# A change to a kernel

A Trainium2 kernel in Tile for eight cores. Each change is traced through the code before it is run; then its result is given, and at the end why.

## The inputs

From the reference program:

~~~python
kernel_name = 'mk_conv_preact_d2_conv_nchw8_71512b'
_drawn_inputs = setup_float32
def setup_float32(seed: int = 0):
    np.random.seed(seed)
    _w = jnp.asarray
    def _rec_inputs():
        import jax
        import jax.numpy as jnp
        _gk = jax.random.key(0)
        x = -9.629e-05 + 1 * jax.random.normal(jax.random.fold_in(_gk, 1), (8, 8, 1024, 1024), jnp.float32)
        return x
    x = _rec_inputs()
    def _L0_conv_setup():
        import jax, jax.numpy as jnp
        import numpy as np
        import math
        B, C_IN, C_OUT = (32, 8, 8)
        H, W = (1024, 1024)
        KH, KW = (3, 3)
        STRIDE = 1
        PAD = 1
        key = jax.random.key(0)
        k1, k2, k3 = jax.random.split(key, 3)
        stdv = math.sqrt(1.0 / (C_IN * KH * KW))
        x = jax.random.normal(k1, (B, C_IN, H, W), dtype=jnp.float32)
        weight = jax.random.uniform(k2, (C_OUT, C_IN, KH, KW), dtype=jnp.float32, minval=-stdv, maxval=stdv)
        bias = jax.random.uniform(k3, (C_OUT,), dtype=jnp.float32, minval=-stdv, maxval=stdv)
        return {'input': x, 'weight': weight, 'bias': bias}
    _L0_conv_all = _L0_conv_setup()
    _L0_conv_in = {k: v for k, v in _L0_conv_all.items() if k in ('weight', 'bias', )}
    del _L0_conv_all
    def _L1_conv_setup():
        import jax, jax.numpy as jnp
        import numpy as np
        key = jax.random.key(0)
        k1, k2, k3 = jax.random.split(key, 3)
        x = jax.random.normal(k1, (16, 8, 1024, 1024), dtype=jnp.float32)
        weight = jax.random.normal(k2, (8, 8, 3, 3), dtype=jnp.float32) * 0.1
        bias = jax.random.normal(k3, (8,), dtype=jnp.float32) * 0.1
        return {'x': x, 'weight': weight, 'bias': bias}
    _L1_conv_all = _L1_conv_setup()
    _L1_conv_in = {k: v for k, v in _L1_conv_all.items() if k in ('weight', 'bias', )}
    del _L1_conv_all
    return {
        "x": x,
        "L0_conv_weight": _L0_conv_in["weight"],
        "L0_conv_bias": _L0_conv_in["bias"],
        "L1_conv_weight": _L1_conv_in["weight"],
        "L1_conv_bias": _L1_conv_in["bias"],
    }
def setup_float32(seed=0):
    import zlib
    import numpy as np
    out = dict(_drawn_inputs(seed))
    spreads = {}
    factors = {}
    for name, (base, spread) in spreads.items():
        noise = np.random.default_rng([zlib.crc32(name.encode()), seed]).standard_normal(out[name].shape)
        drawn = base * np.exp(spread * noise) if base else spread * noise
        out[name] = jnp.asarray(drawn.astype(out[name].dtype))
    for name, factor in factors.items():
        out[name] = (out[name] * factor).astype(out[name].dtype)
    return out
def setup_inputs():
    return {k: jnp.asarray(v).astype(jnp.bfloat16) for k, v in setup_float32(0).items()}
~~~

## The kernel

This version passes the check below.

~~~python
import numpy as np
import concourse.bass as bass
from concourse import mybir
from concourse.expressions import smax, smin
from concourse.libnrt import PhysicalAddress, get_dma_mask_from_physical, logical_to_physical_core_id
BF = mybir.dt.bfloat16
F32 = mybir.dt.float32
A = mybir.ActivationFunctionType
ALU = mybir.AluOpType
ET = mybir.EngineType
AX = mybir.AxisListType
NIMG = 8
C = 1024
CP = 1026
RING = 3
NORM = float(2 * 1024 * 1024)
SIZES = [(1, 1, 2, 2, 2), (2, 2, 2, 2)] + [(2, 2, 2, 2, 2)] * 6
NSTEP = sum(map(len, SIZES))
PHYS = [[logical_to_physical_core_id(lg, nid, trn_type="TRN2") for lg in range(128)] for nid in range(2)]
GROUPS = [list(range(8))]
class Geo:
    def __init__(self, rows, nb, col):
        self.rows, self.nb, self.col = rows, nb, col
        self.off = 136 if rows == 146 else 116
        self.own = 8 if rows == 146 else 4
        self.order = list(range(4, nb)) + list(range(4))
        self.groups = [(16 * g, 16, self.pieces(16 * g, 16)) for g in range(3, rows // 16)]
        if rows % 16:
            self.groups.append((rows // 16 * 16, 4, self.pieces(rows // 16 * 16, 4)))
        self.groups += [(16 * g, 16, self.pieces(16 * g, 16)) for g in range(3)]
        pos = {b: k for k, b in enumerate(self.order)}
        self.ready = [max(pos[b] for b, *_ in ps) for _, _, ps in self.groups]
    def steps(self, sizes):
        out, at = [], 0
        for n in sizes:
            out.append((max(self.ready[at:at + n]), self.groups[at:at + n]))
            at += n
        return out
    def pieces(self, r0, n):
        out, r = [], r0
        while r < r0 + n:
            last = r >= 12 * (self.nb - 1)
            b = self.nb - 1 if last else r // 12
            j = r - self.off if last else r % 12
            k = min(12 - j, r0 + n - r)
            out.append((b, j, k, r - r0))
            r += k
        return out
G8 = Geo(128, 11, 24)
G7 = Geo(146, 13, 0)
ACTPOS = (1, 3, 5, 8)
def geo(i):
    return G8 if i < 2 else G7
def input_shard_spec():
    return {}
def _tables():
    p = np.arange(128)
    row, ch = p // 8, p % 8
    grp = ch // 2
    onehot = (grp[:, None] == np.arange(4)[None, :]).astype(np.float32)
    core = np.zeros((8, 128, 56), np.float32)
    def own(idx, lo, up):
        j = row - idx
        return ((j >= lo) & (j < up)).astype(np.float32)[:, None] * onehot
    for pid in range(8):
        for g, w, last in ((G7, pid - 1, 6), (G8, pid, 7)):
            o = g.col
            m = np.ones((128, 4), np.float32)
            if w == 0:
                m[row < 2, 0] = 0
                m[row < 1, 2] = 0
            if w == last:
                m[row >= 14, 1] = 0
                m[row == 13, 3] = 0
            core[pid, :, o:o + 4] = m
            core[pid, :, o + 4:o + 8] = 1 - m
            if w < 0:
                continue
            hi = 12 if g is G8 or w == last else 10
            core[pid, :, o + 8:o + 12] = own(2, 0, 12) * ((g.nb - 1) * 1024 / NORM)
            core[pid, :, o + 12:o + 16] = own(2, g.own, hi) * (1024 / NORM)
            core[pid, :, o + 16:o + 20] = own(1, 0, 12) / NORM
            core[pid, :, o + 20:o + 24] = own(1, g.own, hi) / NORM
        core[pid, :, 48:52] = own(2, 0, 12) / NORM
        core[pid, :, 52:56] = own(2, 0, 12) * ((G8.nb - 1 - len(ACTPOS)) * 1024 / NORM)
    mask = np.zeros((128, 3, 14), np.float32)
    ident = np.zeros((128, 3, 112), np.float32)
    for kh in range(3):
        for o in range(14):
            mask[row - o == kh, kh, o] = 1
    for o in range(14):
        for c in range(8):
            ident[(row == o + 1) & (ch == c), 1, o * 8 + c] = 1
    shared = np.concatenate([mask.reshape(128, -1), ident.reshape(128, -1)], 1)
    sel = np.zeros((4, 128), np.float32)
    sel[grp, p] = 1
    rep = np.zeros((8, 128), np.float32)
    rep[ch, p] = 1
    return core, shared, sel, rep
def kernel(tc, ins, outs):
    nc = tc.nc
    x, out = ins["x"], outs[0]
    core_np, shared_np, sel_np, rep_np = _tables()
    bf = np.dtype(mybir.dt.np(BF))
    d_core = nc.inline_tensor(core_np, name="d_core")
    d_shared = nc.inline_tensor(shared_np.astype(bf), name="d_shared")
    d_sel = nc.inline_tensor(sel_np, name="d_sel")
    d_rep = nc.inline_tensor(rep_np.astype(bf), name="d_rep")
    pid = nc.sync.partition_id()
    base7 = nc.sync.snap(smax(pid - 1, 0) * 146)
    base8 = nc.sync.snap(pid * 128)
    from contextlib import ExitStack
    with ExitStack() as es:
        pool = es.enter_context(tc.sbuf_pool(name="big", bufs=1))
        small = es.enter_context(tc.sbuf_pool(name="small", bufs=2))
        psum = es.enter_context(tc.psum_pool(name="psum", bufs=3))
        psmall = es.enter_context(tc.psum_pool(name="psmall", bufs=2))
        es.enter_context(tc.manual_schedule(engines={ET.Pool, ET.SP, ET.PE, ET.Activation, ET.DVE}))
        X = [pool.tile([128, 13, CP], BF, name=f"x{q}") for q in range(2)]
        Y = [pool.tile([112, 13, CP], BF, name=f"y{q}") for q in range(2)]
        L = [pool.tile([128, 2, 7, CP], BF, name=f"land{q}") for q in range(RING)]
        core = pool.tile([128, 56], F32, name="core")
        shared = pool.tile([128, 42 + 336], BF, name="shared")
        sel = pool.tile([4, 128], F32, name="sel")
        rep = pool.tile([8, 128], BF, name="rep")
        wc = [pool.tile([8, 73], BF, name=f"wc{q}") for q in range(2)]
        T = [pool.tile([128, 3, 112], BF, name="T0"), pool.tile([128, 3, 96], BF, name="T1")]
        rs_ = [pool.tile([128, 73], F32, name=f"rs{q}") for q in range(2)]
        eps = pool.tile([128, 1], F32, name="eps")
        junk = pool.tile([128, C], BF, name="junk")
        junk2 = pool.tile([128, C], BF, name="junk2")
        zero = pool.tile([128, 512], BF, name="zero")
        recv = {n: [pool.tile([4, 8, 2 * n], F32, name=f"recv{n}{q}") for q in range(2)] for n in (1, 2)}
        dummy = pool.tile([128, 1], F32, name="dummy")
        nc.vector.memset(eps[:], 1e-5)
        nc.vector.memset(zero[:], 0.0)
        nc.scalar.activation(dummy[:], eps[:], A.Sqrt)
        def weights(eng, q, nm):
            with nc.allow_non_contiguous_dma(reason="tiny weights"):
                eng.dma_start(out=wc[q][:, 0:72].rearrange("i (k o) -> i k o", o=8), in_=ins[f"{nm}_conv_weight"][:].rearrange("o i kh kw -> i (kh kw) o"))
                eng.dma_start(out=wc[q][:, 72:73], in_=ins[f"{nm}_conv_bias"][:].unsqueeze(1))
        nc.scalar.dma_start(out=rep[:], in_=d_rep[:])
        weights(nc.scalar, 0, "L0")
        nc.scalar.dma_start(out=shared[:], in_=d_shared[:])
        weights(nc.gpsimd, 1, "L1")
        nc.gpsimd.dma_start(out=core[:], in_=d_core[bass.ds(nc.gpsimd.partition_id(), 1)].rearrange("a p f -> (a p) f"))
        nc.gpsimd.dma_start(out=sel[:], in_=d_sel[:])
        def load(i):
            g = geo(i)
            base = base8 if g is G8 else base7
            xt = X[i % 2]
            xv = x[i].rearrange("c r w -> r c w")
            def go():
                for b in g.order:
                    if b == 0:
                        nc.sync.dma_start(out=xt[16:128, 0, 1:1025], in_=xv[bass.ds(base, 14)])
                        nc.sync.dma_start(out=xt[0:16, 0, 1:1025], in_=xv[bass.ds(smax(base - 2, 0), 2)])
                    elif b == g.nb - 1:
                        nc.sync.dma_start(out=xt[0:112, b, 1:1025], in_=xv[bass.ds(base + (g.off - 2), 14)])
                        nc.sync.dma_start(out=xt[112:128, b, 1:1025], in_=xv[bass.ds(smin(base + (g.off + 12), 1022), 2)])
                    else:
                        nc.sync.dma_start(out=xt[:, b, 1:1025], in_=xv[bass.ds(base + (12 * b - 2), 16)])
            if i < 2:
                go()
            else:
                with tc.If(pid > 0):
                    go()
        load(0)
        load(1)
        masks = shared[:, 0:42].rearrange("p (k o) -> p k o", k=3)
        ident = shared[:, 42:378].rearrange("p (k m) -> p k m", k=3)
        def warm(n):
            ps = psum.tile([128, C], F32, name="ps", tag="conv")
            for _ in range(n):
                nc.tensor.matmul(ps[:, 0:512], lhsT=zero[:, 0:128], rhs=zero[:], start=True, stop=True)
        def spread(q):
            r = psmall.tile([128, 128], F32, name="r", tag="ps")
            nc.tensor.matmul(r[:, 0:73], lhsT=rep[:], rhs=wc[q][:], start=True, stop=True)
            nc.scalar.activation(rs_[q][:], r[:, 0:73], A.Identity)
        def build(q):
            no = 14 if q == 0 else 12
            t = T[q][:].rearrange("p k (o c) -> p k o c", c=8)
            tmp = small.tile([128, 3, no * 8], BF, name="tmp", tag="tmp", bufs=1)
            tv = tmp[:].rearrange("p k (o c) -> p k o c", c=8)
            for kh in range(3):
                mb = masks[:, kh, 0:no].unsqueeze(2).to_broadcast([128, no, 8])
                for kw in range(3):
                    rb = rs_[q][:, kh * 24 + kw * 8:kh * 24 + kw * 8 + 8].unsqueeze(1).to_broadcast([128, no, 8])
                    nc.gpsimd.tensor_tensor((t if kh == 0 else tv)[:, kw], mb, rb, ALU.mult)
                if kh:
                    nc.gpsimd.tensor_tensor(T[q][:], T[q][:], tmp[:], ALU.add)
        def bn_new():
            return small.tile([128, 13, 2, 6], F32, name="bn", tag="bn", bufs=2)
        def bn_block(i, bn, b, slot=None):
            for h in range(2):
                nc.vector.bn_stats(bn[:, b if slot is None else slot, h, :], X[i % 2][:, b, 1 + 512 * h:513 + 512 * h])
        def bn_end(i, bn):
            nb = geo(i).nb
            ag = small.tile([128, 2, 2], F32, name="ag", tag="ag")
            nc.vector.bn_aggr(ag[:, 0, :], bn[:, 0:nb - 1].rearrange("p a b s -> p (a b s)"))
            nc.vector.bn_aggr(ag[:, 1, :], bn[:, nb - 1].rearrange("p b s -> p (b s)"))
            sq = small.tile([128, 2], F32, name="sq", tag="sq")
            nc.vector.tensor_tensor(sq[:], ag[:, :, 0], ag[:, :, 0], ALU.mult)
            nc.vector.tensor_tensor(ag[:, :, 1], ag[:, :, 1], sq[:], ALU.add)
            o = geo(i).col
            return [(ag[:, 0, :], o + 8), (ag[:, 1, :], o + 12)]
        nx = [0]
        def means(pr, mine, at, parts):
            k = parts[0][0].shape[0]
            for j, (ap, o) in enumerate(parts):
                nc.tensor.matmul(pr[0:4, 64:66], lhsT=core[0:k, o:o + 4], rhs=ap, start=j == 0, stop=j == len(parts) - 1)
            nc.vector.tensor_copy(mine[:, at:at + 2], pr[0:4, 64:66])
        def means_y(pr, mine, i, acc):
            g = geo(i)
            nb = g.nb
            prv = pr[0:4, 0:2 * nb].rearrange("p (b s) -> p b s", s=2)
            nc.tensor.matmul(prv[:, 0:nb - 1], lhsT=core[0:112, g.col + 16:g.col + 20], rhs=acc[:, 0:nb - 1, :], start=True, stop=True)
            nc.tensor.matmul(prv[:, nb - 1], lhsT=core[0:112, g.col + 20:g.col + 24], rhs=acc[:, nb - 1, :], start=True, stop=True)
            nc.vector.tensor_reduce(out=mine[:, 0:2], in_=prv.rearrange("p b s -> p s b"), axis=AX.X, op=ALU.add)
        def exchange(y=None, x=None):
            pr = psmall.tile([128, 128], F32, name="pr", tag="ps")
            n = (y is not None) + (x is not None)
            mine = small.tile([4, 2 * n], F32, name="mine", tag=f"mine{n}")
            if y is not None:
                means_y(pr, mine, *y)
            if x is not None:
                means(pr, mine, 2 * n - 2, x)
            rv = recv[n][nx[0] % 2]
            nx[0] += 1
            with tc.collective(replica_groups=GROUPS, shared_outs=[rv[:]], sems=1, stream="st") as cc:
                inc = cc.remote_dma_broadcast_einops(rv[:], mine[:], remote_sem=cc.sems[0], repeat="R p f -> S p R f")
                cc.wait_inc(cc.sems[0], inc, acquire=[rv[:]])
            return [rv[:, :, 2 * j:2 * j + 2] for j in range(n)]
        def prep(i, rv, q):
            g = geo(i)
            kk, mm = (128, 112) if q == 0 else (112, 96)
            pb = psmall.tile([128, 128], F32, name="pb", tag="ps")
            nc.tensor.matmul(pb[:, 0:16].rearrange("p (r s) -> p r s", s=2), lhsT=sel[:], rhs=rv, start=True, stop=True)
            dst = (X if q == 0 else Y)[i % 2]
            st = small.tile([128, 8], F32, name="st", tag="st", bufs=4)
            nc.vector.tensor_reduce(out=st[:, 0:2], in_=pb[:, 0:16].rearrange("p (r s) -> p s r", s=2), axis=AX.X, op=ALU.add)
            nc.vector.scalar_tensor_tensor(out=st[:, 2:3], in0=st[:, 0:1], scalar=st[:, 0:1], in1=st[:, 1:2], op0=ALU.mult, op1=ALU.subtract)
            nc.vector.tensor_scalar(st[:, 2:3], st[:, 2:3], -1.0, 0.0, ALU.mult, ALU.max)
            nc.scalar.activation(st[:, 3:4], st[:, 2:3], A.Sqrt, bias=eps[:])
            hl = small.tile([128, 2], BF, name="hl", tag="hl", bufs=4)
            nc.vector.tensor_copy(hl[:, 0:1], st[:, 0:1])
            nc.vector.tensor_copy(dst[0:kk, 0:g.nb, 0:CP:CP - 1], hl[0:kk, 0:1].unsqueeze(2).to_broadcast([kk, g.nb, 2]))
            nc.vector.tensor_tensor(hl[:, 1:2], st[:, 0:1], hl[:, 0:1], ALU.subtract)
            nc.vector.reciprocal(st[:, 4:5], st[:, 3:4])
            w = small.tile([128, 3, 112], BF, name="w", tag="w", bufs=4)
            for kw in range(3):
                nc.vector.scalar_tensor_tensor(out=w[0:kk, kw, 0:mm], in0=T[q][0:kk, kw], scalar=st[0:kk, 4:5], in1=ident[0:kk, kw, 0:mm], op0=ALU.mult, op1=ALU.add)
            nc.vector.tensor_tensor(st[:, 5:6], rs_[q][:, 72:73], st[:, 0:1], ALU.add)
            nc.vector.tensor_scalar(st[:, 6:8], core[:, g.col + 4 + 2 * q:g.col + 6 + 2 * q], hl[:, 0:1], None, ALU.mult)
            return dict(i=i, q=q, w=w, st=st, hl=hl, pb=pb, c=None)
        def prep_tail(P):
            i, q, w, st, hl, pb = P["i"], P["q"], P["w"], P["st"], P["hl"], P["pb"]
            g = geo(i)
            kk, mm = (128, 112) if q == 0 else (112, 96)
            dst = (X if q == 0 else Y)[i % 2]
            for j in range(6):
                kw, s = j // 2, j % 2
                nc.tensor.matmul(pb[0:mm, 32:33], lhsT=w[0:kk, kw, 0:mm], rhs=hl[0:kk, s:s + 1], start=j == 0, stop=j == 5)
            c = small.tile([112, 1], F32, name="c", tag="c", bufs=4)
            nc.vector.tensor_tensor(c[0:mm], st[0:mm, 5:6], pb[0:mm, 32:33], ALU.subtract)
            lo, up = (0, 16) if q == 0 else (0, 8)
            l = g.nb - 1
            m = g.col + 2 * q
            nc.vector.tensor_scalar(dst[lo:up, 0, :], dst[lo:up, 0, :], core[lo:up, m:m + 1], st[lo:up, 6:7], ALU.mult, ALU.add)
            nc.vector.tensor_scalar(dst[96:kk, l, :], dst[96:kk, l, :], core[96:kk, m + 1:m + 2], st[96:kk, 7:8], ALU.mult, ALU.add)
            P["c"] = c
        def conv(P, b):
            i, q, w = P["i"], P["q"], P["w"]
            src = (X if q == 0 else Y)[i % 2]
            kk, mm = (128, 112) if q == 0 else (112, 96)
            ps = psum.tile([128, C], F32, name="ps", tag="conv")
            for kw in range(3):
                for h in range(2):
                    nc.tensor.matmul(ps[0:mm, h * 512:h * 512 + 512], lhsT=w[0:kk, kw, 0:mm], rhs=src[0:kk, b, h * 512 + kw:h * 512 + kw + 512], start=kw == 0, stop=kw == 2)
            if P["c"] is None:
                prep_tail(P)
            return ps
        def c0blk(P, acc, b):
            ps = conv(P, b)
            yb = Y[P["i"] % 2][:, b, 1:1025]
            nc.scalar.activation(yb, ps[0:112], A.Identity, bias=P["c"][:], accum_out=acc[:, b, 0:1])
            nc.vector.scalar_tensor_tensor(out=junk[0:112], in0=yb, scalar=1.0, in1=yb, op0=ALU.mult, op1=ALU.mult, accum_out=acc[:, b, 1:2])
        def c1blk(P, b):
            ps = conv(P, b)
            nc.scalar.activation(Y[P["i"] % 2][0:96, b, 1:1025], ps[0:96], A.Identity, bias=P["c"][0:96])
        ns = [0]
        pending = []
        def arrivals(root, ph):
            return sum(bin(get_dma_mask_from_physical(ph[root + s], ph[root])).count("1") for s in range(1, 8))
        def stores(i, grps, land):
            g = geo(i)
            ov = out[i].rearrange("c r w -> r c w")
            with tc.If(pid == 0):
                for h, (r0, n, _) in enumerate(grps):
                    if n == 16:
                        for s in range(7):
                            first = (s + 1 if g is G8 else s) * g.rows + r0
                            nc.sync.dma_start(out=ov[first:first + 16], in_=land[:, h, s, 1:1025])
                    else:
                        for r in range(2):
                            rows = out[i][:, r0 + r:r0 + r + 6 * 146 + 1:146].rearrange("c s w -> s c w")
                            nc.sync.dma_start(out=rows, in_=land[56 * r:56 * r + 56, h, 0, 1:1025])
                        nc.sync.dma_start(out=ov[1022:1024], in_=land[112:128, h, 0, 1:1025])
        sent = []
        def moves(i, grps, r):
            out_ = []
            for h, (_, n, pieces) in enumerate(grps):
                if n == 16:
                    out_ += [(b, j, c, 8 * d, h, r - 1) for b, j, c, d in pieces]
                else:
                    ((b, j, _, _),) = pieces
                    out_ += [(b, j + q, 1, 56 * q + 8 * (r - 1), h, 0) for q in range(2)]
                    if r == 7:
                        out_.append((b, j + 2, 2, 112, h, 0))
            return out_
        def sources(i, grps, r):
            return [Y[i % 2][8 * j:8 * (j + c), b] for b, j, c, *_ in moves(i, grps, r)]
        def step(i, grps, lag):
            k = ns[0]
            ns[0] += 1
            land = L[k % RING]
            yt = Y[i % 2]
            with tc.collective(replica_groups=GROUPS, shared_outs=[land[:]], sems=3, stream=f"s{k % 3}") as cc:
                pending.append((cc, i, grps, land))
                due = [pending.pop(0) for _ in range(len(pending) - lag)]
                sent.append((cc, i, grps))
                read = sent[:-1] if k < NSTEP - 1 else sent[:]
                del sent[:len(read)]
                for arm in tc.SwitchCoreId([ET.Pool], n=256):
                    ph = PHYS[arm.node_id_4 & 1]
                    r = arm.logical % 8
                    root = arm.logical - r
                    tgt = PhysicalAddress.from_phys(ph[root])
                    if r == 0:
                        cc.wait_entry_barrier(synchronizes=[])
                        for c2, _, g2, l2 in due:
                            c2.wait_inc(c2.sems[0], arrivals(root, ph), acquire=[l2[:, 0:len(g2)]])
                    else:
                        m = get_dma_mask_from_physical(arm.pa.phys, tgt.phys)
                        own = 1 if r <= 3 else 2
                        def announce(c2, i2, g2):
                            c2.wait_inc(c2.sems[own], bin(m).count("1"), acquire_for_writing=sources(i2, g2, r), block_collective=k >= NSTEP - 4)
                        for one in read:
                            if one[0] is not cc:
                                announce(*one)
                        pcs = [([src], [bass.Dst(land[p:p + 8 * c, h, t], rid=tgt.rid, pnc=tgt.pnc, write_sem=cc.sems[0].sem)])
                               for src, (_, _, c, p, h, t) in zip(sources(i, grps, r), moves(i, grps, r))]
                        cc.remote_dma_fused([bass.RemoteDMATransfer(dma_engine_mask=m, pieces=pcs)], local_sem=cc.sems[own])
                        for one in read:
                            if one[0] is cc:
                                announce(*one)
            if geo(i) is G8:
                ov = out[i].rearrange("c r w -> r c w")
                with tc.If(pid == 0):
                    for r0, _, pieces in grps:
                        for b, j, c, d in pieces:
                            nc.sync.dma_start(out=ov[r0 + d:r0 + d + c], in_=yt[8 * j:8 * (j + c), b, 1:1025])
            for _, i2, g2, l2 in due:
                stores(i2, g2, l2)
        spread(0)
        warm(16)
        spread(1)
        build(0)
        g = geo(0)
        dv = [b for k, b in enumerate(g.order) if k not in ACTPOS and b != g.nb - 1]
        bn = bn_new()
        accx = small.tile([128, 2, len(ACTPOS)], F32, name="accx", tag="accx", bufs=1)
        for k, b in enumerate(g.order):
            if k in ACTPOS:
                j = ACTPOS.index(k)
                xb = X[0][:, b, 1:1025]
                nc.scalar.activation(junk2[:], xb, A.Identity, accum_out=accx[:, 0, j:j + 1])
                nc.scalar.activation(junk2[:], xb, A.Square, accum_out=accx[:, 1, j:j + 1])
            else:
                bn_block(0, bn, b, dv.index(b) if b in dv else None)
        warm(12)
        ag = small.tile([128, 3, 2], F32, name="ag0", tag="ag0", bufs=1)
        nc.vector.bn_aggr(ag[:, 0, :], bn[:, 0:len(dv)].rearrange("p a b s -> p (a b s)"))
        nc.vector.bn_aggr(ag[:, 1, :], bn[:, g.nb - 1].rearrange("p b s -> p (b s)"))
        nc.vector.tensor_reduce(out=ag[:, 2, :], in_=accx[:], axis=AX.X, op=ALU.add)
        sq = small.tile([128, 2], F32, name="sq", tag="sq")
        nc.vector.tensor_tensor(sq[:], ag[:, 0:2, 0], ag[:, 0:2, 0], ALU.mult)
        nc.vector.tensor_tensor(ag[:, 0:2, 1], ag[:, 0:2, 1], sq[:], ALU.add)
        (rv,) = exchange(x=[(ag[:, 0, :], 52), (ag[:, 1, :], g.col + 12), (ag[:, 2, :], 48)])
        bn1 = bn_new()
        o1 = list(geo(1).order)
        bn_block(1, bn1, o1.pop(0))
        warm(3)
        P0 = prep(0, rv, 0)
        warm(4)
        build(1)
        for q in range(2):
            nc.gpsimd.memset(X[q][:, G8.nb:13, :], 0.0)
        acc = small.tile([112, 13, 2], F32, name="acc", tag="acc")
        for k, b in enumerate(g.order):
            c0blk(P0, acc, b)
            if k in (1, 3, 5):
                bn_block(1, bn1, o1.pop(0))
        load(2)
        warm(8)
        (rv,) = exchange(y=(0, acc))
        bn_block(1, bn1, o1.pop(0))
        warm(5)
        P1 = prep(0, rv, 1)
        warm(6)
        for i in range(NIMG):
            g = geo(i)
            todo = g.steps(SIZES[i])
            done = [0]
            def c1(n):
                for _ in range(n):
                    if done[0] == g.nb:
                        return
                    c1blk(P1, g.order[done[0]])
                    while todo and todo[0][0] <= done[0]:
                        step(i, todo.pop(0)[1], 0 if ns[0] < 2 or ns[0] == NSTEP - 1 else 1)
                    done[0] += 1
            if i == 0:
                c1(4)
                for b in o1:
                    bn_block(1, bn1, b)
                (rv,) = exchange(x=bn_end(1, bn1))
                c1(2)
                P0 = prep(1, rv, 0)
            if i + 1 == NIMG:
                c1(99)
                break
            acc = small.tile([112, 13, 2], F32, name="acc", tag="acc")
            gn = geo(i + 1)
            ahead = i + 2 < NIMG
            left = list(geo(i + 2).order) if ahead else []
            bnx = bn_new() if ahead else None
            n1, given = g.nb - (3 if i == 0 else 5) - done[0], 0
            for k, b in enumerate(gn.order):
                c0blk(P0, acc, b)
                if left:
                    bn_block(i + 2, bnx, left.pop(0))
                want = (k + 1) * n1 // gn.nb
                c1(want - given)
                given = want
            if i + 3 < NIMG:
                load(i + 3)
            for b in left:
                bn_block(i + 2, bnx, b)
            rvs = exchange(y=(i + 1, acc), x=bn_end(i + 2, bnx) if ahead else None)
            c1(4)
            P1n = prep(i + 1, rvs[0], 1)
            if ahead:
                P0 = prep(i + 2, rvs[1], 0)
            c1(99)
            P1 = P1n
~~~

## The check

Each version is built for the chip and then run in the instruction-level simulator with its race detector on. The run must end, and the outputs must be finite and agree with the reference within bounds. A version can fail by a data race, a semaphore race, a deadlock, NaN or inf, wrong values, a read of memory that it has not written, or a refusal by the build. The simulator fills memory that was never written with NaN and refuses most reads of bytes that still belong to an earlier tile. Tile gives a tile its slot at its first write; tiles of one tag take their slots in the order in which the code first writes them, while other ready work may be reordered; a deadlock over slots is found when the kernel is built. The race detector takes semaphore waits and drains, with what follows from them, as order. Queue order serves between TensorE's matmuls and transposes, except in the row-tile case below; on another engine it does not order a compute instruction's write after an earlier compute instruction's read, whatever the distance. It also counts as data races, when nothing orders them, two engines on one PSUM bank and 32-partition quadrant, reads included; two matmuls from different row tiles of one tiling mode into one bank and quadrant; and two Pool instructions in which different Q7 cores both read or both write the same 16 partitions, the cores being counted from each operand's start partition. A wait on an engine's compute instruction covers its earlier compute instructions. Most reads of SBUF or PSUM bytes last written under another tensor's name are refused, padding included.

## Change 1, to the kernel above

~~~diff
--- before.py
+++ after.py
@@ -14,7 +14,7 @@
 CP = 1026
 RING = 3
 NORM = float(2 * 1024 * 1024)
-SIZES = [(1, 1, 2, 2, 2), (2, 2, 2, 2)] + [(2, 2, 2, 2, 2)] * 6
+SIZES = [(1, 1, 2, 2, 2)] * 2 + [(2, 2, 2, 2, 2)] * 6
 NSTEP = sum(map(len, SIZES))
 PHYS = [[logical_to_physical_core_id(lg, nid, trn_type="TRN2") for lg in range(128)] for nid in range(2)]
 GROUPS = [list(range(8))]
@@ -48,7 +48,7 @@
         return out
 G8 = Geo(128, 11, 24)
 G7 = Geo(146, 13, 0)
-ACTPOS = (1, 3, 5, 8)
+ACTPOS = (1, 3, 6, 8)
 def geo(i):
     return G8 if i < 2 else G7
 def input_shard_spec():
@@ -210,12 +210,14 @@
             for j, (ap, o) in enumerate(parts):
                 nc.tensor.matmul(pr[0:4, 64:66], lhsT=core[0:k, o:o + 4], rhs=ap, start=j == 0, stop=j == len(parts) - 1)
             nc.vector.tensor_copy(mine[:, at:at + 2], pr[0:4, 64:66])
-        def means_y(pr, mine, i, acc):
+        def means_y(pr, mine, i, acc, extra=False):
             g = geo(i)
             nb = g.nb
             prv = pr[0:4, 0:2 * nb].rearrange("p (b s) -> p b s", s=2)
             nc.tensor.matmul(prv[:, 0:nb - 1], lhsT=core[0:112, g.col + 16:g.col + 20], rhs=acc[:, 0:nb - 1, :], start=True, stop=True)
-            nc.tensor.matmul(prv[:, nb - 1], lhsT=core[0:112, g.col + 20:g.col + 24], rhs=acc[:, nb - 1, :], start=True, stop=True)
+            nc.tensor.matmul(prv[:, nb - 1], lhsT=core[0:112, g.col + 20:g.col + 24], rhs=acc[:, nb - 1, :], start=True, stop=not extra)
+            if extra:
+                nc.tensor.matmul(prv[:, nb - 1], lhsT=core[0:112, g.col + 16:g.col + 20], rhs=acc[:, 13, :], start=False, stop=True)
             nc.vector.tensor_reduce(out=mine[:, 0:2], in_=prv.rearrange("p b s -> p s b"), axis=AX.X, op=ALU.add)
         def exchange(y=None, x=None):
             pr = psmall.tile([128, 128], F32, name="pr", tag="ps")
@@ -253,22 +255,25 @@
             nc.vector.tensor_tensor(st[:, 5:6], rs_[q][:, 72:73], st[:, 0:1], ALU.add)
             nc.vector.tensor_scalar(st[:, 6:8], core[:, g.col + 4 + 2 * q:g.col + 6 + 2 * q], hl[:, 0:1], None, ALU.mult)
             return dict(i=i, q=q, w=w, st=st, hl=hl, pb=pb, c=None)
-        def prep_tail(P):
+        def bias(P):
             i, q, w, st, hl, pb = P["i"], P["q"], P["w"], P["st"], P["hl"], P["pb"]
-            g = geo(i)
             kk, mm = (128, 112) if q == 0 else (112, 96)
-            dst = (X if q == 0 else Y)[i % 2]
             for j in range(6):
                 kw, s = j // 2, j % 2
                 nc.tensor.matmul(pb[0:mm, 32:33], lhsT=w[0:kk, kw, 0:mm], rhs=hl[0:kk, s:s + 1], start=j == 0, stop=j == 5)
             c = small.tile([112, 1], F32, name="c", tag="c", bufs=4)
             nc.vector.tensor_tensor(c[0:mm], st[0:mm, 5:6], pb[0:mm, 32:33], ALU.subtract)
+            P["c"] = c
+        def borders(P):
+            i, q, st = P["i"], P["q"], P["st"]
+            g = geo(i)
+            kk = 128 if q == 0 else 112
+            dst = (X if q == 0 else Y)[i % 2]
             lo, up = (0, 16) if q == 0 else (0, 8)
             l = g.nb - 1
             m = g.col + 2 * q
             nc.vector.tensor_scalar(dst[lo:up, 0, :], dst[lo:up, 0, :], core[lo:up, m:m + 1], st[lo:up, 6:7], ALU.mult, ALU.add)
             nc.vector.tensor_scalar(dst[96:kk, l, :], dst[96:kk, l, :], core[96:kk, m + 1:m + 2], st[96:kk, 7:8], ALU.mult, ALU.add)
-            P["c"] = c
         def conv(P, b):
             i, q, w = P["i"], P["q"], P["w"]
             src = (X if q == 0 else Y)[i % 2]
@@ -277,35 +282,44 @@
             for kw in range(3):
                 for h in range(2):
                     nc.tensor.matmul(ps[0:mm, h * 512:h * 512 + 512], lhsT=w[0:kk, kw, 0:mm], rhs=src[0:kk, b, h * 512 + kw:h * 512 + kw + 512], start=kw == 0, stop=kw == 2)
-            if P["c"] is None:
-                prep_tail(P)
+                if kw == 1 and P["c"] is None:
+                    bias(P)
             return ps
-        def c0blk(P, acc, b):
+        def c0blk(P, acc, b, parts=1):
             ps = conv(P, b)
-            yb = Y[P["i"] % 2][:, b, 1:1025]
-            nc.scalar.activation(yb, ps[0:112], A.Identity, bias=P["c"][:], accum_out=acc[:, b, 0:1])
-            nc.vector.scalar_tensor_tensor(out=junk[0:112], in0=yb, scalar=1.0, in1=yb, op0=ALU.mult, op1=ALU.mult, accum_out=acc[:, b, 1:2])
-        def c1blk(P, b):
+            w = C // parts
+            for h in range(parts):
+                at = 13 if h else b
+                yb = Y[P["i"] % 2][:, b, 1 + h * w:1 + h * w + w]
+                nc.scalar.activation(yb, ps[0:112, h * w:h * w + w], A.Identity, bias=P["c"][:], accum_out=acc[:, at, 0:1])
+                nc.vector.scalar_tensor_tensor(out=junk[0:112, 0:w], in0=yb, scalar=1.0, in1=yb, op0=ALU.mult, op1=ALU.mult, accum_out=acc[:, at, 1:2])
+        def c1blk(P, b, eng=None):
             ps = conv(P, b)
-            nc.scalar.activation(Y[P["i"] % 2][0:96, b, 1:1025], ps[0:96], A.Identity, bias=P["c"][0:96])
+            yb = Y[P["i"] % 2][0:96, b, 1:1025]
+            if eng is nc.vector:
+                nc.vector.tensor_scalar(yb, ps[0:96], P["c"][0:96], None, ALU.add)
+            else:
+                nc.scalar.activation(yb, ps[0:96], A.Identity, bias=P["c"][0:96])
         ns = [0]
         pending = []
-        def arrivals(root, ph):
-            return sum(bin(get_dma_mask_from_physical(ph[root + s], ph[root])).count("1") for s in range(1, 8))
-        def stores(i, grps, land):
+        def arrivals(root, ph, ranks):
+            return sum(bin(get_dma_mask_from_physical(ph[root + s], ph[root])).count("1") for s in ranks)
+        def stores(i, grps, land, ranks):
             g = geo(i)
             ov = out[i].rearrange("c r w -> r c w")
-            with tc.If(pid == 0):
-                for h, (r0, n, _) in enumerate(grps):
-                    if n == 16:
-                        for s in range(7):
-                            first = (s + 1 if g is G8 else s) * g.rows + r0
-                            nc.sync.dma_start(out=ov[first:first + 16], in_=land[:, h, s, 1:1025])
-                    else:
-                        for r in range(2):
-                            rows = out[i][:, r0 + r:r0 + r + 6 * 146 + 1:146].rearrange("c s w -> s c w")
-                            nc.sync.dma_start(out=rows, in_=land[56 * r:56 * r + 56, h, 0, 1:1025])
-                        nc.sync.dma_start(out=ov[1022:1024], in_=land[112:128, h, 0, 1:1025])
+            for h, (r0, n, pieces) in enumerate(grps):
+                if 0 in ranks:
+                    for b, j, c, d in pieces:
+                        nc.sync.dma_start(out=ov[r0 + d:r0 + d + c], in_=Y[i % 2][8 * j:8 * (j + c), b, 1:1025])
+                elif n == 16:
+                    for r in ranks:
+                        first = (r if g is G8 else r - 1) * g.rows + r0
+                        nc.sync.dma_start(out=ov[first:first + 16], in_=land[:, h, r - 1, 1:1025])
+                else:
+                    for r in range(2):
+                        rows = out[i][:, r0 + r:r0 + r + 6 * 146 + 1:146].rearrange("c s w -> s c w")
+                        nc.sync.dma_start(out=rows, in_=land[56 * r:56 * r + 56, h, 0, 1:1025])
+                    nc.sync.dma_start(out=ov[1022:1024], in_=land[112:128, h, 0, 1:1025])
         sent = []
         def moves(i, grps, r):
             out_ = []
@@ -320,14 +334,26 @@
             return out_
         def sources(i, grps, r):
             return [Y[i % 2][8 * j:8 * (j + c), b] for b, j, c, *_ in moves(i, grps, r)]
-        def step(i, grps, lag):
+        def step(i, grps):
             k = ns[0]
             ns[0] += 1
             land = L[k % RING]
-            yt = Y[i % 2]
-            with tc.collective(replica_groups=GROUPS, shared_outs=[land[:]], sems=3, stream=f"s{k % 3}") as cc:
-                pending.append((cc, i, grps, land))
-                due = [pending.pop(0) for _ in range(len(pending) - lag)]
+            apart = k < 2
+            with tc.collective(replica_groups=GROUPS, shared_outs=[land[:]], sems=4 if apart else 3, stream=f"s{k % 3}") as cc:
+                old = pending[:]
+                del pending[:]
+                mine = [(cc, 0, i, grps, land, range(1, 4) if apart else range(1, 8))]
+                if apart:
+                    pending.append((cc, 3, i, grps, land, range(4, 8)))
+                if geo(i) is G8:
+                    mine.append((None, None, i, grps, land, range(0, 1)))
+                if apart:
+                    due = mine[::-1] + old
+                elif k == NSTEP - 1:
+                    due = old + mine
+                else:
+                    due = old
+                    pending.extend(mine)
                 sent.append((cc, i, grps))
                 read = sent[:-1] if k < NSTEP - 1 else sent[:]
                 del sent[:len(read)]
@@ -338,8 +364,9 @@
                     tgt = PhysicalAddress.from_phys(ph[root])
                     if r == 0:
                         cc.wait_entry_barrier(synchronizes=[])
-                        for c2, _, g2, l2 in due:
-                            c2.wait_inc(c2.sems[0], arrivals(root, ph), acquire=[l2[:, 0:len(g2)]])
+                        for c2, at, i2, g2, l2, ranks in due:
+                            if c2 is not None:
+                                c2.wait_inc(c2.sems[at], arrivals(root, ph, ranks), acquire=[l2[:, 0:len(g2), ranks[0] - 1:ranks[-1]]])
                     else:
                         m = get_dma_mask_from_physical(arm.pa.phys, tgt.phys)
                         own = 1 if r <= 3 else 2
@@ -348,24 +375,22 @@
                         for one in read:
                             if one[0] is not cc:
                                 announce(*one)
-                        pcs = [([src], [bass.Dst(land[p:p + 8 * c, h, t], rid=tgt.rid, pnc=tgt.pnc, write_sem=cc.sems[0].sem)])
+                        sem = cc.sems[3 if apart and r > 3 else 0].sem
+                        pcs = [([src], [bass.Dst(land[p:p + 8 * c, h, t], rid=tgt.rid, pnc=tgt.pnc, write_sem=sem)])
                                for src, (_, _, c, p, h, t) in zip(sources(i, grps, r), moves(i, grps, r))]
                         cc.remote_dma_fused([bass.RemoteDMATransfer(dma_engine_mask=m, pieces=pcs)], local_sem=cc.sems[own])
                         for one in read:
                             if one[0] is cc:
                                 announce(*one)
-            if geo(i) is G8:
-                ov = out[i].rearrange("c r w -> r c w")
-                with tc.If(pid == 0):
-                    for r0, _, pieces in grps:
-                        for b, j, c, d in pieces:
-                            nc.sync.dma_start(out=ov[r0 + d:r0 + d + c], in_=yt[8 * j:8 * (j + c), b, 1:1025])
-            for _, i2, g2, l2 in due:
-                stores(i2, g2, l2)
+            for part in ([[one] for one in due] if k < 3 else [due]):
+                if part:
+                    with tc.If(pid == 0):
+                        for _, _, i2, g2, l2, ranks in part:
+                            stores(i2, g2, l2, ranks)
         spread(0)
-        warm(16)
         spread(1)
         build(0)
+        warm(28)
         g = geo(0)
         dv = [b for k, b in enumerate(g.order) if k not in ACTPOS and b != g.nb - 1]
         bn = bn_new()
@@ -378,36 +403,37 @@
                 nc.scalar.activation(junk2[:], xb, A.Square, accum_out=accx[:, 1, j:j + 1])
             else:
                 bn_block(0, bn, b, dv.index(b) if b in dv else None)
-        warm(12)
         ag = small.tile([128, 3, 2], F32, name="ag0", tag="ag0", bufs=1)
         nc.vector.bn_aggr(ag[:, 0, :], bn[:, 0:len(dv)].rearrange("p a b s -> p (a b s)"))
         nc.vector.bn_aggr(ag[:, 1, :], bn[:, g.nb - 1].rearrange("p b s -> p (b s)"))
-        nc.vector.tensor_reduce(out=ag[:, 2, :], in_=accx[:], axis=AX.X, op=ALU.add)
         sq = small.tile([128, 2], F32, name="sq", tag="sq")
         nc.vector.tensor_tensor(sq[:], ag[:, 0:2, 0], ag[:, 0:2, 0], ALU.mult)
         nc.vector.tensor_tensor(ag[:, 0:2, 1], ag[:, 0:2, 1], sq[:], ALU.add)
+        nc.vector.tensor_reduce(out=ag[:, 2, :], in_=accx[:], axis=AX.X, op=ALU.add)
         (rv,) = exchange(x=[(ag[:, 0, :], 52), (ag[:, 1, :], g.col + 12), (ag[:, 2, :], 48)])
-        bn1 = bn_new()
-        o1 = list(geo(1).order)
-        bn_block(1, bn1, o1.pop(0))
-        warm(3)
+        bnx = bn_new()
+        left = list(geo(1).order)
+        bn_block(1, bnx, left.pop(0))
+        warm(5)
         P0 = prep(0, rv, 0)
-        warm(4)
+        warm(5)
         build(1)
         for q in range(2):
             nc.gpsimd.memset(X[q][:, G8.nb:13, :], 0.0)
-        acc = small.tile([112, 13, 2], F32, name="acc", tag="acc")
+        acc = small.tile([112, 14, 2], F32, name="acc", tag="acc")
         for k, b in enumerate(g.order):
-            c0blk(P0, acc, b)
-            if k in (1, 3, 5):
-                bn_block(1, bn1, o1.pop(0))
+            c0blk(P0, acc, b, 2 if k == g.nb - 1 else 1)
+            if k == 0:
+                borders(P0)
+            if k in (1, 3):
+                bn_block(1, bnx, left.pop(0))
         load(2)
-        warm(8)
-        (rv,) = exchange(y=(0, acc))
-        bn_block(1, bn1, o1.pop(0))
+        warm(7)
+        (rv,) = exchange(y=(0, acc, True))
+        bn_block(1, bnx, left.pop(0))
         warm(5)
         P1 = prep(0, rv, 1)
-        warm(6)
+        warm(5)
         for i in range(NIMG):
             g = geo(i)
             todo = g.steps(SIZES[i])
@@ -416,41 +442,46 @@
                 for _ in range(n):
                     if done[0] == g.nb:
                         return
-                    c1blk(P1, g.order[done[0]])
+                    c1blk(P1, g.order[done[0]], nc.vector if i == 0 and done[0] == 1 else None)
+                    if done[0] == 1:
+                        borders(P1)
                     while todo and todo[0][0] <= done[0]:
-                        step(i, todo.pop(0)[1], 0 if ns[0] < 2 or ns[0] == NSTEP - 1 else 1)
+                        step(i, todo.pop(0)[1])
                     done[0] += 1
-            if i == 0:
-                c1(4)
-                for b in o1:
-                    bn_block(1, bn1, b)
-                (rv,) = exchange(x=bn_end(1, bn1))
-                c1(2)
-                P0 = prep(1, rv, 0)
+            if i < 2:
+                c1(7 if i == 0 else 4)
+                for b in left:
+                    bn_block(i + 1, bnx, b)
+                (rv,) = exchange(x=bn_end(i + 1, bnx))
+                c1(1)
+                P0 = prep(i + 1, rv, 0)
             if i + 1 == NIMG:
                 c1(99)
                 break
-            acc = small.tile([112, 13, 2], F32, name="acc", tag="acc")
+            acc = small.tile([112, 14, 2], F32, name="acc", tag="acc")
             gn = geo(i + 1)
             ahead = i + 2 < NIMG
             left = list(geo(i + 2).order) if ahead else []
             bnx = bn_new() if ahead else None
-            n1, given = g.nb - (3 if i == 0 else 5) - done[0], 0
+            n1, given = g.nb - {0: 0, 1: 2}.get(i, 5) - done[0], 0
             for k, b in enumerate(gn.order):
                 c0blk(P0, acc, b)
-                if left:
+                if k == 0:
+                    borders(P0)
+                if left and (i or k % 3 != 2):
                     bn_block(i + 2, bnx, left.pop(0))
                 want = (k + 1) * n1 // gn.nb
                 c1(want - given)
                 given = want
             if i + 3 < NIMG:
                 load(i + 3)
-            for b in left:
-                bn_block(i + 2, bnx, b)
-            rvs = exchange(y=(i + 1, acc), x=bn_end(i + 2, bnx) if ahead else None)
+            merged = i and ahead
+            rvs = exchange(y=(i + 1, acc), x=bn_end(i + 2, bnx) if merged else None)
             c1(4)
+            if left:
+                bn_block(i + 2, bnx, left.pop(0))
             P1n = prep(i + 1, rvs[0], 1)
-            if ahead:
+            if merged:
                 P0 = prep(i + 2, rvs[1], 0)
             c1(99)
             P1 = P1n
~~~

### Trace

1. The hunks, in order.
 - `SIZES`: image 1 takes five steps; `NSTEP` goes from 39 to 40.
 - `ACTPOS` changes from `(1, 3, 5, 8)` to `(1, 3, 6, 8)`; it touches `accx`, `bn`, `dv` and `d_core` columns 52:56.
 - `means_y` gains `extra`: one more matmul into column pair `nb - 1` of `pr`, reading `acc[:, 13, :]`.
 - `prep_tail` splits into `bias` (PSUM `pb`, tile `c`) and `borders` (rows of X or Y).
 - `conv` calls `bias` after kw 1; `c0blk` gains `parts`; `c1blk` gains a Vector branch.
 - `arrivals` and `stores` take `ranks`; `stores` also writes core 0's own rows.
 - `step`: a fourth semaphore for k < 2, a new `due`/`pending` scheme, and the `If` blocks.
 - Start-up: `warm` calls move, `tensor_reduce` moves, `bn1`/`o1` become `bnx`/`left`, `acc` becomes 14 wide.
 - Main loop: separate x exchanges for images 1 and 2, and new pacing.

2. `SIZES`. `G8` has 8 groups (3..7, then 0..2), and 1+1+2+2+2 = 8. Five steps for image 1 plus five for image 0 plus 30 give 40. `moves` and `land` still see at most two groups, which fits `land` of shape [128, 2, 7, CP]. Closed.

3. `ACTPOS`. It holds positions, not block numbers: `for k, b in enumerate(g.order): if k in ACTPOS`. For `G8`, `self.order = list(range(4, nb)) + list(range(4))` with nb = 11 gives:
 - k 0..6 → blocks 4, 5, 6, 7, 8, 9, 10
 - k 7..10 → blocks 0, 1, 2, 3

 The old positions 1, 3, 5, 8 were blocks 5, 7, 9, 1. The new positions 1, 3, 6, 8 are blocks 5, 7, 10, 1. Block 10 is `g.nb - 1`. Does anything else still treat block 10 as a DVE block?

4. Following block 10 at start-up. `dv = [b for k, b in enumerate(g.order) if k not in ACTPOS and b != g.nb - 1]` is now 4, 6, 8, 9, 0, 2, 3: seven entries, six before. Trips of the loop:
 - k=0, b=4: `bn_block(0, bn, 4, 0)` writes slot 0.
 - k=5, b=9: `dv.index(9)` = 3, slot 3 written.
 - k=6, b=10: in `ACTPOS`, so two activations fill `accx[:, 0, 2]` and `accx[:, 1, 2]`; `bn_block` is not called.
 - k=10, b=3: slot 6.

 The `None` slot, which would place statistics at `bn[:, 10]`, was reachable only for b = 10 in the else branch. That branch no longer sees it. Slots written: 0..6 only.

5. The read. `nc.vector.bn_aggr(ag[:, 1, :], bn[:, g.nb - 1].rearrange("p b s -> p (b s)"))` reads `bn[:, 10]`, 12 floats per partition. `bn` comes from `bn_new()`, the first tile of tag "bn" (bufs=2), and no earlier tile used its slot. Could a memset cover it? The memsets write only `eps`, `zero` and, later, `X[q]`. So slot 10 is read before any write, on every core and every schedule.

6. What follows from it. The memory holds the simulator's NaN filling; if the read were let through, `ag[:, 1, :]` would become NaN, `sq` too, and `means` would multiply it with `core[:, g.col + 12 ...]`. Zero weights do not remove NaN from a matmul sum. `mine` and, after the broadcast, `rv` would carry it into `prep(0, rv, 0)`. Even with defined bytes the weights would be off: column 52 uses `(G8.nb - 1 - len(ACTPOS)) * 1024` = 6 blocks against seven averaged, and column 48 counts block 10 by `own(2, 0, 12)` rather than `own(2, 4, 12)`, which would count its overlapping rows twice. These come later than the read.

7. `means_y` with `extra`. The first matmul starts on columns 0..19, the second on 20..21 with `stop=not extra`, the third with `start=False` on 20..21. The Trainium skill's PSUM page says a start clears bits of the bank but no data, and that a later matmul adds where the bit is set; the second matmul set those bits. The split block is order[10] = 3, an ordinary block, so weight column +16 is right. `acc[:, 13, :]` is written by `c0blk` with parts 2 at h = 1. Closed.

8. `bias` inside `conv`. Its matmuls write `pb`, a psmall tile in a bank separate from the two banks of `ps`, so their `start` does not clear the bits of the open group. The slots of tag "ps" run pr, pb(P1), pr, pb(P0), pr, pb(P1n) at images 0 and 1; `c1(7)` issues P1's `bias` before P0's pb is first written into that slot. No slot cycle appears.

9. `borders` after the first or second block. Rows of block 0 and block nb-1 are altered; these stand at positions 7 and 6 in `G8`, 9 and 8 in `G7`. `c1` calls it at `done[0] == 1`, well before. Closed.

10. The Vector branch of `c1blk`: PSUM in, bf16 SBUF out, and a [96,1] F32 pointer scalar from SBUF. One tensor input from PSUM is legal.

11. Steps. k=0: due is own rows then near ranks, and pending holds far0. k=1: due is own, near1, far0; pending holds far1. k=2: due is far1. Near waits use `sems[0]` with ranks 1..3, far waits `sems[3]` with 4..7, matching `3 if apart and r > 3 else 0`. Land slot 0 is reused at k=3, after far0's store was traced at k=1. Do image 1's last own rows (blocks 1..3 of Y[1]) get stored before image 3's c0 overwrites them? With n1 = 8, image 2's first step comes when its third block is done, at k=4; blocks 1..3 are written at k=10..12. Closed by that order.

12. Statistics bookkeeping. Image 1: 1+2+1 popped, 7 left, finished after `c1(7)`. Image 2: 8 popped in the loop (k = 2, 5, 8 skipped), one after, 4 finished at i=1 before `bn_end(2, bnx)`. All slots are filled there. The receive buffers of n=1 alternate over five exchanges; each earlier read is a TensorE matmul before the next exchange's `pr` matmul, and that one feeds what is sent.

13. Weighing. The later hunks close on what is printed. The fault is the move of position 5 to 6 in `ACTPOS`, which takes the last block away from the only writer of `bn[:, 10]` while `bn_aggr` still reads it. It is certain and precedes the first exchange. NaN statistics would be its consequence if the read were let through, wrong weights a further one. The forecast is a read of never-written memory, with NaN the nearest alternative label.

Verdict before the run: it reads memory that it has not written, or goes out of bounds (chance of passing: 2 in 100).

### Result

The version read memory that it had not written, or went out of bounds.

~~~text
concourse.bass_interp.WorkerFailure: Worker process crashed during simulation: 1 (exit code 1), 2 (exit code 1), 3 (exit code 1), 4 (exit code 1), 5 (exit code 1), 6 (exit code 1), 7 (exit code 1), 8 (exit code 1)
Worker 1 raised RuntimeError: Attempt to read data for sbuf tensor bn_222 (id: 33) accessed memory that's uninitialized
(The other workers' errors are in this exception's `raised`, and on stderr.)
~~~

## Trying a fix

Steps 3 to 5 found it. The message's `bn_222` is the start-up `bn`; its uninitialized bytes are `bn[:, 10]`, left unwritten because position 6 is block 10. The repair tried returns block 10 to `bn_block`; position 5 also restores six averaged blocks, matching column 52.

~~~diff
--- before.py
+++ after.py
@@ -49,5 +49,5 @@
 G8 = Geo(128, 11, 24)
 G7 = Geo(146, 13, 0)
-ACTPOS = (1, 3, 6, 8)
+ACTPOS = (1, 3, 5, 8)
 def geo(i):
     return G8 if i < 2 else G7
~~~

Block 10 again takes the `None` slot and writes `bn[:, 10]`; `dv` has six entries, and ScalarE sums blocks 5, 7, 9 and 1, so all weights fit. The patch adds no tile and no bytes. The risk lies in what the early stop hid: the split near and far semaphores, the delayed stores of core 0's own rows, and the separate exchange for image 2. Recounting them shows no conflict, so passing is likely. Chance of passing: 83 in 100.

The patched version passed the check.

The pass confirms that the `ACTPOS` value was the only fault the check finds here; the patched version was not run on a chip. The patch cures it: block 10 again reaches `bn_block`. It gives up the change's new choice of ScalarE blocks and leaves every other hunk. Position 7, block 0, in place of 6 is another place that keeps slot 10 written and six blocks averaged; no run tried it.

## Why change 1 failed

The rule comes from the check's text, that a read of memory the version has not written fails: each slot that `bn_aggr` reads needs an earlier write. Before the change position 6 was not in `ACTPOS`, so block 10 fell to the else branch, the one writer of its own slot. By the code a chip would be harmed too (not run): stale bytes would enter the statistics of image 0, under wrong weights.

The trace in hindsight. The forecast was right by the right cause. Steps 3 to 5 decided it. The patched version changes only the `ACTPOS` value, so the doubts closed in steps 7 to 12 are settled for the check.

Step 12's "alternate over five exchanges" is false: the calls with n=1 are x0, y0, x1, y1, x2 and the last y7, six.

To carry over. When a change edits a tuple of positions in a reordered list, map each position to its block and check that a block read by its own slot still reaches the one branch that writes it.
